# A change to a kernel

A Trainium2 kernel in raw Bass. Each change is traced through the code before it is run; then its result is given, and at the end why.

## The inputs

From the reference program:

~~~python
kernel_name = 'mk_decoder_postln_d2_seqx_r8_df1e29'
~~~

The reference program's inputs, by name, type and shape:

~~~text
x: float32 [1, 1024, 128]
ctx_1024: float32 [1, 6404, 128]
mask_BxS2_ik0: int32 [1, 6404]
L0_attn_W_qkv: float32 [384, 128]
L0_attn_W_out: float32 [128, 128]
L0_xattn_Wq: float32 [128, 128]
L0_xattn_bq: float32 [128]
L0_xattn_Wk: float32 [128, 128]
L0_xattn_bk: float32 [128]
L0_xattn_Wv: float32 [128, 128]
L0_xattn_bv: float32 [128]
L0_xattn_Wo: float32 [128, 128]
L0_xattn_bo: float32 [128]
L0_ffn_Wqkv: float32 [6, 128, 3072]
L0_ffn_q_scale: float32 [6, 64]
L0_ffn_k_scale: float32 [6, 64]
L0_ffn_Wo: float32 [6, 1024, 128]
L0_ffn_ln_g: float32 [6, 128]
L0_ffn_ln_b: float32 [6, 128]
L0_ffn_W1: float32 [6, 128, 682]
L0_ffn_b1: float32 [6, 682]
L0_ffn_W2: float32 [6, 341, 128]
L0_ffn_b2: float32 [6, 128]
L1_attn_qkv_w: float32 [384, 128]
L1_attn_q_norm_w: float32 [8]
L1_attn_q_norm_b: float32 [8]
L1_attn_k_norm_w: float32 [8]
L1_attn_k_norm_b: float32 [8]
L1_attn_proj_w: float32 [128, 128]
L1_attn_proj_b: float32 [128]
L1_xattn_Wq: float32 [128, 1024]
L1_xattn_Wk: float32 [128, 1024]
L1_xattn_Wv: float32 [128, 1024]
L1_xattn_Wo: float32 [1024, 128]
L1_xattn_bo: float32 [128]
L1_ffn_w_gate: float32 [384, 128]
L1_ffn_w_up: float32 [384, 128]
L1_ffn_w_down: float32 [128, 384]
~~~

## The kernel

This version passes the check below. Parts that the changes do not touch are left out, as marked.

~~~python
from contextlib import ExitStack
import numpy as np
import concourse.bass as bass
from concourse import mybir
F32 = mybir.dt.float32
F32R = mybir.dt.float32r
BF16 = mybir.dt.bfloat16
ALU = mybir.AluOpType
ACT = mybir.ActivationFunctionType
AX = mybir.AxisListType
P = 128
T = 1024
D = 128
NTOK = T // P
BANK = 512
EPS = 1e-5
MASKED = -1e30
KEYS = 6404
SMALL_HEADS = 16
SMALL_DIM = D // SMALL_HEADS
GROUP = 64
WIN = 32
LDIM = 64
LHEADS = 16
LINNER = LHEADS * LDIM
LPAIRS = LHEADS // 2
SPAN = P + WIN
HID = int(D * 4 * 2 / 3)
HCH = [(0, 128), (128, 128), (256, HID - 256)]
QDIM = 384
QBLOCK = 32
# ... lines 32 to 37 stand in the diff
        self.sems = []
        ctx.callback(self.clear_semaphores)
    def clear_semaphores(self):
        if self.sems:
            self.nc.clear_and_free_semaphores(self.sems)
            self.nc.all_engine_barrier()
    def sb(self, name, shape, dt=F32):
        return self.ctx.enter_context(self.nc.sbuf_tensor(f"{self.tag}_{name}", shape, dt))
    def ps(self, name, shape, dt=F32):
        return self.ctx.enter_context(self.nc.psum_tensor(f"{self.tag}_{name}", shape, dt))
    def sem(self, name):
        self.sems.append(self.nc.alloc_semaphore(f"{self.tag}_{name}"))
        return self.sems[-1]
class Norm:
    def __init__(self, s, name, z, out, ones, eps, psum, ready, ready_per, work=None):
        self.z, self.out, self.ones, self.eps, self.psum = z, out, ones, eps, psum
        self.ready, self.ready_per = ready, ready_per
        self.dev, self.sq = work or (s.sb(f"{name}_dev", [P, T]), s.sb(f"{name}_sq", [P, T]))
# ... lines 56 to 60 left out
        self.inv_done = s.sem(f"{name}_inv_done")
        self.gain_done = s.sem(f"{name}_gain_done")
        self.done = s.sem(f"{name}_done")
    def tensor(self, pe, i=None, c=1):
        pe.wait_ge(self.ready, at(i, self.ready_per, c))
        for h in range(2):
            last = pe.matmul(self.psum[:, h * BANK:(h + 1) * BANK], self.ones[:],
                             self.z[:, h * BANK:(h + 1) * BANK], start=True, stop=True)
        last.then_inc(self.mean_done, 1)
        pe.wait_ge(self.sq_done, at(i, 1, 1))
        for h in range(2):
            last = pe.matmul(self.psum[:, h * BANK:(h + 1) * BANK], self.ones[:],
                             self.sq[:, h * BANK:(h + 1) * BANK], start=True, stop=True)
        last.then_inc(self.var_done, 1)
    def vector(self, dve, i=None, gain=None, shift=None):
        dve.wait_ge(self.mean_done, at(i, 1, 1))
        dve.tensor_tensor(self.dev[:], self.z[:], self.psum[:], ALU.subtract).then_inc(self.dev_done, 1)
        dve.wait_ge(self.std_done, at(i, 1, 1))
        dve.reciprocal(self.sq[:], self.sq[:]).then_inc(self.inv_done, 1)
        dve.wait_ge(self.inv_done, at(i, 1, 1))
        if gain is None:
            dve.tensor_tensor(self.out[:], self.dev[:], self.sq[:], ALU.mult).then_inc(self.done, 1)
        else:
# ... lines 84 to 86 left out
            dve.tensor_scalar(self.out[:], self.dev[:], shift, None, ALU.add).then_inc(self.done, 1)
    def scalar(self, act, i=None):
        act.wait_ge(self.dev_done, at(i, 1, 1))
        act.activation(self.sq[:], self.dev[:], ACT.Square).then_inc(self.sq_done, 1)
        act.wait_ge(self.var_done, at(i, 1, 1))
        act.activation(self.sq[:], self.psum[:], ACT.Sqrt, bias=self.eps[:, 0:1]).then_inc(self.std_done, 1)
def load_stage(nc, A, g):
    with ExitStack() as ctx:
        s = Scope(nc, ctx, "load")
        loaded = s.sem("loaded")
        block = ctx.enter_context(nc.Block())
        @block.sync
        def _(sp):
            sp.dma_start(g.xT[:], A["xT"]).then_inc(loaded, 16)
            sp.dma_start(g.ident[:], A["ident"]).then_inc(loaded, 16)
            sp.wait_ge(loaded, 32)
        @block.vector
        def _(dve):
            dve.memset(g.mean_mat[:], 1.0 / D)
            dve.memset(g.eps[:], EPS)
def linear_attention_stage(nc, A, g):
    BUCKET = 64
    NB = T // BUCKET
    with ExitStack() as ctx:
# ... lines 111 to 120 left out
        sums = s.sb("sums", [P, NB, D + 1])
# ... lines 122 to 149 left out
        norm = Norm(s, "ln", z, g.xT, g.mean_mat, g.eps, norm_ps, z_done, 0)
        block = ctx.enter_context(nc.Block())
        heads = lambda ap: ap.rearrange("p (h e) -> p h e", e=SMALL_DIM)
        @block.sync
        def _(sp):
            sp.dma_start(w_qkv[:], A["W_qkvT"]).then_inc(loaded, 16)
            sp.dma_start(w_out[:], A["W_outT"]).then_inc(loaded, 16)
            sp.dma_start(same_head[:], A["same_head"]).then_inc(loaded, 16)
        @block.tensor
        def _(pe):
# ... lines 160 to 171 left out
            for n in range(NB):
                if n >= 2:
                    pe.wait_ge(sums_done, n - 1)
                lo = BUCKET * (n % 2)
# ... lines 176 to 257 left out
class Wide:
    def __init__(self, tag, keys, groups, heads, scale, q_src, k_src, v_src, biased, masked, ctx):
        self.tag, self.keys, self.groups, self.heads, self.scale = tag, keys, groups, heads, scale
        self.q_src, self.k_src, self.v_src = q_src, k_src, v_src
        self.biased, self.masked, self.ctx = biased, masked, ctx
def wide_attention_stage(nc, A, g, cfg):
    N, G, H = cfg.keys, cfg.groups, cfg.heads
    chunks = [(c, min(BANK, N - c)) for c in range(0, N, BANK)]
    wides = [(c, min(2 * BANK, N - c)) for c in range(0, N, 2 * BANK)]
    tiles = [(c, min(P, N - c)) for c in range(0, N, P)]
    vgroups = [tiles[c:c + 8] for c in range(0, len(tiles), 8)]
    NT, NCH, NW = len(tiles), len(chunks), len(wides)
    RING = NCH + len(vgroups)
    WCOLS = 2 * P + GROUP
    with ExitStack() as ctx:
        s = Scope(nc, ctx, cfg.tag)
        w = s.sb("w", [P, WCOLS + 2 + (GROUP if cfg.biased else 0)])
        w_o = s.sb("w_o", [P, P])
        bias_o = s.sb("bias_o", [P, 1])
        k_hl = s.sb("k_hl", [P, N], F32R)
        k_h1 = s.sb("k_h1", [P, N], F32R)
        v_h1 = s.sb("v_h1", [P, NT, P], F32R)
        v_l0 = s.sb("v_l0", [P, NT, P], F32R)
        q_hh = s.sb("q_hh", [P, T], F32R)
        q_lm = s.sb("q_lm", [P, T], F32R)
        p_full = s.sb("p_full", [P, 2, T])
        p_hi = s.sb("p_hi", [P, 2, T], F32R)
        p_lo = s.sb("p_lo", [P, 2, T], F32R)
        peaks = s.sb("peaks", [P, NTOK, NW])
        peak = s.sb("peak", [P, NTOK])
        inv = s.sb("inv", [GROUP, T])
# ... lines 289 to 302 left out
        acc = s.ps("acc", [P, T])
        aux = s.ps("aux", [P, T])
        pair = lambda j: score[:, 2 * (j % 2):2 * (j % 2) + 2, :]
        consts = s.sem("consts")
        ready = s.sem("ready")
        pool_set = s.sem("pool_set")
        w_loaded = s.sem("w_loaded")
# ... lines 310 to 314 left out
        hi_done = s.sem("hi_done")
# ... lines 316 to 323 left out
        s_ps = s.sem("s_ps")
        exp_done = s.sem("exp_done")
        lo_done = s.sem("lo_done")
        pv_done = s.sem("pv_done")
        inv_done = s.sem("inv_done")
        o_link = s.sem("o_link")
        o_done = s.sem("o_done")
        y_ps = s.sem("y_ps")
        y_sum = s.sem("y_sum")
        o_clear = s.sem("o_clear")
        norm = Norm(s, "ln", y, g.xT, g.mean_mat, g.eps, aux, y_sum, 0,
                    work=(p_full[:, 0, :], p_full[:, 1, :]))
        if cfg.ctx:
            ctxT = s.sb("ctxT", [P, N])
            ctx_loaded = s.sem("ctx_loaded")
            cfg.k_src = cfg.v_src = ctxT
        block = ctx.enter_context(nc.Block())
# ... lines 341 to 496 left out
        def _(pool):
            cells = ((k_h1[GROUP:P, :], 0.0), (v_l0[:, :, GROUP:P], 0.0), (v_h1[:, :, GROUP:P], 1.0),
                     (q_lm[GROUP:P, :], 0.0), (w_o[GROUP:P, :], 0.0), (k_h1[GROUP:GROUP + 1, :], 1.0))
            for n, (ap, value) in enumerate(cells):
                if n:
                    pool.wait_ge(pool_set, n)
                pool.memset(ap.bitcast(F32), value).then_inc(pool_set, 1)
            pool.wait_ge(pool_set, len(cells))
            pool.sem_inc(ready, 1)
# ... lines 506 to 603 left out
def masked_attention_stage(nc, A, g):
    NCH = A["mask_rows"].shape[0]
    G, H = D // GROUP, GROUP // SMALL_DIM
    HEADS = G * H
    NT = BANK // P
    TILES = HEADS * NT
    SCALE = SMALL_DIM ** -0.5
    with ExitStack() as outer:
        s = Scope(nc, outer, "msk")
        w = s.sb("w", [P, G, 2 * P + GROUP + 2 + GROUP])
        w_o = s.sb("w_o", [P, G, D])
        bias_o = s.sb("bias_o", [P, 1])
# ... lines 616 to 618 left out
        q_lm = s.sb("q_lm", [P, G, T], F32R)
        q_head = s.sb("q_head", [P, 2, T], F32R)
        top = s.sb("top", [P, NTOK, HEADS])
# ... lines 622 to 624 left out
        cols = lambda h: slice(h * BANK, (h + 1) * BANK)
# ... lines 626 to 629 left out
            consts = s.sb("consts", [NCH, 2 * NCH + 2])
# ... lines 631 to 641 left out
            def _(sp):
                for to, src in ((mask[:], A["mask_rows"]), (consts[:], A["chunk_consts"]),
                                (w[:], A["L0_xattn_w"].rearrange("o p n -> p o n")),
                                (w_o[0:GROUP], A["L0_xattn_wo"].rearrange("o p n -> p o n")),
                                (bias_o[:], A["L0_xattn_bo"]), (head_rows[:], A["head_rows"]),
                                (peak_rows[:], A["peak_rows"])):
                    sp.dma_start(to, src).then_inc(loaded, 16)
# ... lines 649 to 662 left out
            def _(act):
                for n in range(G):
                    act.wait_ge(q_done, n + 1)
                    act.activation(q_hi[:, n, :], q_ps[:, n, :], ACT.Identity, bias=w[:, n, BK - 1:BK])\
                       .then_inc(hi_done, 1)
            @block.gpsimd
            def _(pool):
                pool.memset(q_lm[GROUP:P, :, :].bitcast(F32), 0.0)
                pool.memset(w_o[GROUP:P, :, :], 0.0)
# ... lines 672 to 698 left out
        with ExitStack() as ctx:
            s = Scope(nc, ctx, "mx")
            keys = s.sb("keys", [P, BANK])
            k_hl = s.sb("k_hl", [P, G, BANK], F32R)
# ... lines 703 to 705 left out
            part = s.sb("part", [P, 2, NTOK])
            k_ps = s.ps("k_ps", [P, G, BANK])
            sc = s.ps("sc", [P, 2, 2, BANK])
# ... lines 709 to 713 left out
            def _(sp):
                with sp.Fori(0, count(sp)) as a:
                    c, start = chunk(sp, a)
                    sp.wait_ge(S["lo_done"], a * (G + 1) + 1)
                    sp.dma_start(keys[:], A["ctxT"][:, bass.ds(start, BANK)]).then_inc(S["loaded"], 16)
                    sp.dma_start(m_int[:], A["mask_rows"][bass.ds(c, 1), :]).then_inc(S["loaded"], 16)
# ... lines 720 to 741 left out
            def _(act):
                with act.Fori(0, count(act)) as a:
                    for n in range(G):
                        act.wait_ge(S["k_done"], a * G + (n + 1))
                        act.activation(k_hl[:, n, :], k_ps[:, n, :], ACT.Identity, bias=w[:, n, BK:BK + 1])\
                           .then_inc(S["hi_done"], 1)
# ... lines 748 to 750 left out
                dve.sem_inc(S["lo_done"], 1)
# ... lines 752 to 780 left out
        with ExitStack() as ctx:
            s = Scope(nc, ctx, "pv")
            keys = s.sb("keys", [P, BANK])
            k_hl = s.sb("k_hl", [P, G, BANK], F32R)
            k_h1 = s.sb("k_h1", [P, G, BANK], F32R)
            v_full = s.sb("v_full", [P, G, NT, GROUP])
            v_h1 = s.sb("v_h1", [P, G, NT, P], F32R)
            v_l0 = s.sb("v_l0", [P, G, NT, P], F32R)
# ... lines 789 to 791 left out
            p_full = s.sb("p_full", [P, 2, T])
            p_hi = s.sb("p_hi", [P, 2, T], F32R)
            p_lo = s.sb("p_lo", [P, 2, T], F32R)
            sums = s.sb("sums", [P, G, T])
            o = s.sb("o", [P, G, T])
            y = s.sb("y", [P, T])
            sc = s.ps("sc", [P, 4, BANK])
            acc = s.ps("acc", [P, 2, T])
# ... lines 800 to 803 left out
            norm = Norm(s, "ln", y, g.xT, g.mean_mat, g.eps, sc[:, 0:2, :].rearrange("p a b -> p (a b)"),
# ... lines 805 to 807 left out
            def _(sp):
                with sp.Fori(0, count(sp)) as a:
                    c, start = chunk(sp, a)
                    sp.wait_ge(S["proj_done"], a * (2 * G) + 1)
                    sp.dma_start(keys[:], A["ctxT"][:, bass.ds(start, BANK)]).then_inc(S["loaded"], 16)
                    sp.dma_start(m_int[:], A["mask_cols"][:, bass.ds(c * NT, NT)]).then_inc(S["loaded"], 16)
            @block.tensor
            def _(pe):
# ... lines 816 to 822 left out
                with pe.Fori(0, count(pe)) as a:
# ... lines 824 to 829 left out
                    for n in range(G):
                        for j in range(NT):
                            last = pe.matmul(sc[:, G + n, j * GROUP:(j + 1) * GROUP], keys[:, j * P:(j + 1) * P],
                                             w[:, n, 2 * P:2 * P + GROUP], start=True, stop=True,
                                             skip_group_check=True)
                        last.then_inc(S["proj_ps"], 1)
                    pe.wait_ge(S["proj_done"], a * (2 * G) + (2 * G + 1))
                    for x in range(TILES + 1):
                        hd, j = x // NT, x % NT
                        if x < TILES:
# ... lines 840 to 843 left out
                            key = slice(j * P, (j + 1) * P)
# ... lines 845 to 850 left out
                        if x >= 1:
# ... lines 852 to 856 left out
                            for h in range(2):
                                to = acc[:, hd % 2, cols(h)]
# ... lines 859 to 873 left out
            def _(act):
# ... lines 875 to 878 left out
                act.sem_inc(S["exp_done"], 1)
                with act.Fori(0, count(act)) as a:
                    for n in range(G):
                        act.wait_ge(S["proj_ps"], a * (2 * G) + (n + 1))
                        act.activation(k_hl[:, n, :], sc[:, n, :], ACT.Identity, bias=w[:, n, BK:BK + 1])\
                           .then_inc(S["hi_done"], 1)
                    for n in range(G):
                        act.wait_ge(S["vf_done"], a * G + (n + 1))
                        act.activation(v_h1[:, n, :, 0:GROUP], v_full[:, n, :, :], ACT.Identity)\
                           .then_inc(S["hi_done"], 1)
                    for x in range(TILES):
                        act.wait_ge(S["s_ps"], a * TILES + (x + 1))
                        if x >= 2:
                            act.wait_ge(S["pv_done"], a * TILES + (x - 1))
                        src = sc[:, 2 * (x % 2):2 * (x % 2) + 2, :]
# ... lines 894 to 896 left out
                        last.then_inc(S["exp_done"], 1)
                norm.scalar(act)
            @block.gpsimd
            def _(pool):
                cells = ((k_h1[GROUP:P], 0.0), (v_l0[:, :, :, GROUP:P], 0.0), (v_h1[:, :, :, GROUP:P], 1.0),
                         (k_h1[GROUP:GROUP + H], 1.0))
                for n, (ap, value) in enumerate(cells):
                    if n:
                        pool.wait_ge(S["pool_set"], n)
                    pool.memset(ap.bitcast(F32), value).then_inc(S["pool_set"], 1)
                pool.wait_ge(S["pool_set"], len(cells))
                pool.sem_inc(S["set_up"], 1)
            @block.vector
            def _(dve):
                dve.memset(sums[:], 0.0)
                dve.memset(o[:], 0.0).then_inc(S["set_up"], 1)
                dve.wait_ge(S["set_up"], 2)
                dve.wait_ge(S["top_row"], G)
                dve.sem_inc(S["proj_done"], 1)
                dve.sem_inc(S["acc_free"], 1)
                with dve.Fori(0, count(dve)) as a:
                    dve.wait_ge(S["loaded"], a * 32 + 32)
                    dve.tensor_scalar(m_key[:], m_int[:], 0.0, -3e38, ALU.is_equal, ALU.mult)
                    def head_queries(hd):
                        if hd >= 2:
                            dve.wait_ge(S["s_ps"], a * TILES + NT * (hd - 1))
# ... lines 923 to 926 left out
                    for n in range(G):
                        dve.wait_ge(S["hi_done"], a * (2 * G) + (n + 1))
                        dve.tensor_copy(k_h1[0:GROUP, n, :], k_hl[0:GROUP, n, :])
                        dve.scalar_tensor_tensor(out=k_hl[GROUP:P, n, :], in0=sc[GROUP:P, n, :],
                                                 scalar=w[GROUP:P, n, BK:BK + 1], in1=k_hl[GROUP:P, n, :],
                                                 op0=ALU.add, op1=ALU.subtract).then_inc(S["proj_done"], 1)
                    for n in range(G):
                        dve.wait_ge(S["proj_ps"], a * (2 * G) + (G + n + 1))
                        dve.tensor_tensor(v_full[:, n, :, :],
                                          sc[:, G + n, 0:NT * GROUP].rearrange("p (t e) -> p t e", e=GROUP),
                                          w[:, n, BV:BV + GROUP].unsqueeze(1).to_broadcast([P, NT, GROUP]), ALU.add)\
                           .then_inc(S["vf_done"], 1)
                    head_queries(0)
                    for n in range(G):
                        dve.wait_ge(S["hi_done"], a * (2 * G) + (G + n + 1))
                        dve.tensor_tensor(v_l0[:, n, :, 0:GROUP], v_full[:, n, :, :], v_h1[:, n, :, 0:GROUP],
                                          ALU.subtract).then_inc(S["proj_done"], 1)
                    def evacuate(hd):
                        dve.wait_ge(S["pv_done"], a * TILES + NT * (hd + 1))
                        dve.wait_ge(S["acc_free"], a * HEADS + (hd + 1))
                        dve.scalar_tensor_tensor(out=sums[:, hd // H, :], in0=acc[:, hd % 2, :],
                                                 scalar=head_rows[:, hd % H:hd % H + 1], in1=sums[:, hd // H, :],
                                                 op0=ALU.mult, op1=ALU.add).then_inc(S["acc_free"], 1)
                    for hd in range(HEADS):
                        if hd + 1 < HEADS:
                            head_queries(hd + 1)
                        for j in range(NT):
                            x = hd * NT + j
                            dve.wait_ge(S["exp_done"], a * TILES + (x + 2))
                            if x >= 2:
                                dve.wait_ge(S["pv_done"], a * TILES + (x - 1))
                            dve.tensor_tensor(p_lo[:, x % 2, :], p_full[:, x % 2, :], p_hi[:, x % 2, :],
                                              ALU.subtract).then_inc(S["lo_done"], 1)
# ... lines 960 to 963 left out
                inv = (y[0:GROUP, :], p_full[0:GROUP, 0, :])
                for n in range(G):
                    last = dve.reciprocal(inv[n], sums[GROUP:P, n, :])
                last.then_inc(S["inv_done"], 1)
                dve.wait_ge(S["inv_done"], 1)
                for n in range(G):
                    last = dve.tensor_tensor(o[0:GROUP, n, :], sums[0:GROUP, n, :],
                                             inv[n], ALU.mult)
                last.then_inc(S["o_done"], 1)
                dve.wait_ge(S["o_done"], 1)
                dve.wait_ge(S["y_ps"], 1)
# ... lines 975 to 980 stand in the diff
        s = Scope(nc, ctx, "pre")
        w_qk = s.sb("w_qk", [P, 2 * D])
        gain = s.sb("gain", [P, 2 * D])
        shift = s.sb("shift", [P, 2 * D])
        qk = s.sb("qk", [P, NTOK, 2 * D])
        sq = s.sb("sq", [P, NTOK, 2 * D])
        mean = s.sb("mean", [P, NTOK * HD])
        std = s.sb("std", [P, NTOK * HD])
        kmean = s.sb("kmean", [P, 1])
        qk_ps = s.ps("qk_ps", [P, 4, BANK])
        tr_ps = s.ps("tr_ps", [P, 2 * T])
# ... lines 992 to 1000 left out
        block = ctx.enter_context(nc.Block())
        heads = lambda ap: ap.rearrange("p t (h e) -> p (t h) e", e=SMALL_DIM)
        spread = lambda ap: ap.unsqueeze(2).to_broadcast([P, NTOK * HD, SMALL_DIM])
        @block.sync
        def _(sp):
            sp.dma_start(w_qk[:], A["L1_w_qkT"]).then_inc(loaded, 16)
            sp.dma_start(gain[:], A["L1_gain"]).then_inc(loaded, 16)
            sp.dma_start(shift[:], A["L1_shift"]).then_inc(loaded, 16)
        @block.tensor
        def _(pe):
            pe.wait_ge(loaded, 48)
            for t in range(NTOK):
                pe.matmul(qk_ps[:, t // 2, (t % 2) * 2 * D:(t % 2 + 1) * 2 * D], g.xT[:, t * P:(t + 1) * P],
                          w_qk[:], start=True, stop=True, skip_group_check=True).then_inc(qk_done, 1)
            pe.wait_ge(normed, 1)
            for a in range(2):
                for t in range(NTOK):
                    last = pe.transpose(tr_ps[:, a * T + t * P:a * T + (t + 1) * P], qk[:, t, a * D:(a + 1) * D],
                                        g.ident[:])
                last.then_inc(tr_done, 1)
        @block.scalar
        def _(act):
            act.wait_ge(dev_done, 1)
            act.activation(sq[:], qk[:], ACT.Square).then_inc(sq_done, 1)
            act.wait_ge(var_done, 1)
            act.activation(std[:], std[:], ACT.Sqrt, bias=g.eps[:, 0:1], scale=1.0 / SMALL_DIM).then_inc(std_done, 1)
        @block.vector
        def _(dve):
# ... lines 1029 to 1034 left out
            src = qk_ps[:].rearrange("p a (b h e) -> p (a b h) e", b=2, e=SMALL_DIM)
            linked(dve.tensor_reduce(mean[:], src, AX.X, ALU.add))
            linked(dve.tensor_scalar(mean[:], mean[:], 1.0 / SMALL_DIM, None, ALU.mult))
            dve.tensor_tensor(heads(qk[:]), src, spread(mean[:]), ALU.subtract).then_inc(dev_done, 1)
            dve.wait_ge(sq_done, 1)
            dve.tensor_reduce(std[:], heads(sq[:]), AX.X, ALU.add).then_inc(var_done, 1)
# ... lines 1041 to 1053 left out
def local_stage(nc, A, g):
    L = A["L0_ffn_w"].shape[0]
    with ExitStack() as ctx:
        s = Scope(nc, ctx, "loc")
        w_qkv = s.sb("w_qkv", [P, 3 * LINNER])
        w_o = s.sb("w_o", [P, LPAIRS, D])
# ... lines 1060 to 1088 left out
        sc = s.ps("sc", [P, 2, BANK])
# ... lines 1090 to 1093 left out
        S = {n: s.sem(n) for n in names}
        norm_in = s.sem("norm_in")
        norm = Norm(s, "ln", xs[:, WIN:WIN + T], xn, g.mean_mat, g.eps, sc[:].rearrange("p a b -> p (a b)"),
# ... lines 1097 to 1103 left out
        block = ctx.enter_context(nc.Block())
        @block.sync
        def _(sp):
            sp.dma_start(rope[:], A["rope"]).then_inc(S["consts"], 16)
            sp.dma_start(band[:], A["band"]).then_inc(S["consts"], 16)
            with sp.Fori(0, L) as i:
                sp.wait_ge(S["w_free"], i)
                for to, name, view in ((w_qkv, "L0_ffn_w", "o p n -> (o p) n"), (w_1, "L0_ffn_w1", "o p n -> (o p) n"),
                                       (w_o, "L0_ffn_wo", "o p c n -> (o p) c n"),
                                       (w_2, "L0_ffn_w2", "o p c n -> (o p) c n"),
                                       (vec, "L0_ffn_vec", "o p n -> (o p) n"),
                                       (scales, "L0_ffn_scales", "o p c n -> (o p) c n")):
                    src = A[name][bass.ds(i, 1)]
                    sp.dma_start(to[:], src.rearrange(view)).then_inc(S["w_loaded"], 16)
        NDMA = 6
        def items():
# ... lines 1120 to 1207 left out
        def _(act):
            act.wait_ge(S["setup"], 4)
            with act.Fori(0, L) as i:
                for t in range(NTOK):
# ... lines 1212 to 1233 left out
                    for b in range(2):
                        x = TR * t + 2 + b
                        act.wait_ge(S["tr_ps"], i * (TR * NTOK) + (x + 1))
                        for odd in range(2):
                            rows = slice(64 * odd, 64 * odd + 64)
                            keys = tr[rows, x % 2, :].rearrange("p (c q) -> p c q", q=P)
# ... lines 1240 to 1376 left out
def quantised_stage(nc, A, g):
    NQ = QDIM // P
    with ExitStack() as ctx:
# ... lines 1380 to 1385 left out
        up = s.sb("up", [P, NQ, T])
        gate = s.sb("gate", [P, NQ, T])
        sig = s.sb("sig", [P, NQ, T])
        part = s.sb("part", [P, 2])
        top = s.sb("top", [P, 1])
        step = s.sb("step", [P, 2])
# ... lines 1392 to 1396 left out
        S = {n: s.sem(n) for n in names}
        norm = Norm(s, "ln", z, x, g.mean_mat, g.eps, big[:, 0, :], S["z_done"], 0)
        block = ctx.enter_context(nc.Block())
        @block.sync
        def _(sp):
            for n, name in enumerate(("q_gate", "q_up", "q_down")):
                sp.dma_start(raw[:, n * QDIM:(n + 1) * QDIM], A[name]).then_inc(S["loaded"], 16)
            sp.wait_ge(norm.done, 1)
            sp.dma_start(A["outT"], x[:]).then_inc(S["stored"], 16)
            sp.wait_ge(S["stored"], 16)
# ... lines 1407 to 1433 left out
        def _(act):
            for n in range(3):
                act.wait_ge(S["tr_ps"], n + 1)
                act.activation(wT[:, n * NQ:(n + 1) * NQ, :],
                               tr[:, 0:NQ * P].rearrange("p (c o) -> p c o", o=P), ACT.Copy).then_inc(S["wT_done"], 1)
            act.wait_ge(S["sig_in"], 1)
            act.activation(sig[:], gate[:], ACT.Sigmoid).then_inc(S["sig_done"], 1)
            norm.scalar(act)
        @block.gpsimd
        def _(pool):
            for n in range(5):
                pool.wait_ge(S["top_in"], n + 1)
                pool.partition_all_reduce(top[:], part[:, 0:1], P, bass.bass_isa.ReduceOp.max)\
                    .then_inc(S["top_done"], 1)
        @block.vector
        def _(dve):
# ... lines 1450 to 1460 left out
            def act_qdq(src, dst, axis):
# ... lines 1462 to 1465 left out
                dve.tensor_tensor(part[:, 0:1], part[:, 0:1], part[:, 1:2], ALU.max).then_inc(S["top_in"], 1)
                dve.wait_ge(S["top_done"], n_top[0])
# ... lines 1468 to 1484 left out
            dve.memset(part[:, 1:2], 0.0).then_inc(S["x_done"], 1)
            dve.wait_ge(S["up_ps"], 1)
            linked(dve.tensor_copy(up[:], big[:]))
            dve.memset(part[:, 1:2], 0.0).then_inc(S["up_read"], 1)
# ... lines 1489 to 1491 left out
            act_qdq(gate[:], gate[:], AX.XY)
            dve.memset(part[:, 1:2], 0.0).then_inc(S["sig_in"], 1)
# ... lines 1494 to 1497 left out
            act_qdq(gate[:], gate[:], AX.XY)
            linked(dve.tensor_tensor(gate[:], gate[:], up[:], ALU.mult))
            act_qdq(gate[:], gate[:], AX.XY)
            dve.memset(part[:, 1:2], 0.0).then_inc(S["o_done"], 1)
            dve.wait_ge(S["y_ps"], 1)
            dve.tensor_tensor(z[:], g.xT[:], tr[:], ALU.add).then_inc(S["z_done"], 1)
            norm.vector(dve)
class Globals:
    pass
def decoder(nc, A, stages):
    with ExitStack() as ctx:
        g = Globals()
        s = Scope(nc, ctx, "all")
        g.xT = s.sb("xT", [P, T])
        g.ident = s.sb("ident", [P, P])
        g.mean_mat = s.sb("mean_mat", [P, P])
        g.eps = s.sb("eps", [P, 1])
        keys = KEYS
# ... lines 1516 to 1520 left out
        if "C" in stages:
            local_stage(nc, A, g)
        if "D" in stages:
            with ExitStack() as inner:
                s = Scope(nc, inner, "mid")
                g.qnT = s.sb("qnT", [P, T])
                g.knT = s.sb("knT", [P, T])
                small_heads_prologue(nc, A, g)
# ... lines 1529 to 1536 stand in the diff
            with ExitStack() as inner:
                s = Scope(nc, inner, "dump")
                stored = s.sem("stored")
                block = inner.enter_context(nc.Block())
                @block.sync
                def _(sp):
                    sp.dma_start(A["outT"], g.xT[:]).then_inc(stored, 16)
                    sp.wait_ge(stored, 16)
def layouts(x):
    x = {k: np.asarray(v) for k, v in x.items()}
    a = {}
    a["xT"] = x["x"][0].T
    keys = x["mask_BxS2_ik0"].shape[1]
    padded = -(-keys // BANK) * BANK
    a["ctxT"] = np.zeros((D, padded), np.float32)
    a["ctxT"][:, :keys] = x["ctx_1024"][0].T
    mask = np.zeros(padded, np.int32)
    mask[:keys] = x["mask_BxS2_ik0"][0]
# ... lines 1555 to 1559 left out
    a["ident"] = np.eye(P, dtype=np.float32)
# ... lines 1561 to 1567 left out
    def groups(n, wq, wk, wv, wo, extra=()):
        cols = lambda w, i: w[:, i * GROUP:(i + 1) * GROUP]
        packed = [np.concatenate([cols(wq, i), cols(wq, i), cols(wk, i), cols(wk, i), cols(wv, i)]
                                 + [e(i) for e in extra], axis=1) for i in range(n)]
        return np.stack(packed), wo.reshape(n, GROUP, D)
# ... lines 1573 to 1575 left out
    a["L0_xattn_w"], a["L0_xattn_wo"] = groups(
        2, x["L0_xattn_Wq"], x["L0_xattn_Wk"], x["L0_xattn_Wv"], x["L0_xattn_Wo"],
        (lambda i: twice(bq, i), lambda i: twice(bk, i), lambda i: np.tile(bv[i * GROUP:(i + 1) * GROUP], (P, 1))))
    a["L0_xattn_bo"] = col(x["L0_xattn_bo"])
    zero2 = (lambda i: np.zeros((P, 2), np.float32),)
    eye = np.eye(D, dtype=np.float32)
    qkv = x["L1_attn_qkv_w"].T
    a["L1_attn_w"], a["L1_attn_wo"] = groups(2, eye, eye, qkv[:, 2 * D:], x["L1_attn_proj_w"].T, zero2)
    a["L1_attn_bo"] = col(x["L1_attn_proj_b"])
# ... lines 1585 to 1592 stand in the diff
    t = np.arange(T, dtype=np.float32)
    freqs = (t[:, None] * inv_freq[None, :]).astype(np.float32)
    freqs = np.concatenate([freqs, freqs], -1)
    base = ((half + np.float32(0.4 * LDIM)) / np.float32(1.4 * LDIM)).astype(np.float32)
    power = ((t - T // 2) / (WIN // 2)).astype(np.float32)
    scale = (base[None, :] ** power[:, None]).astype(np.float32)
    scale = np.concatenate([scale, scale], -1)
    sign = np.where(np.arange(LDIM) < LDIM // 2, np.float32(-1), np.float32(1))
    cos, sin = np.cos(freqs), np.sin(freqs) * sign
    inv = np.float32(1.0) / scale
    tables = np.stack([cos * scale, sin * scale, cos * inv, sin * inv]).astype(np.float32)
    a["rope"] = tables.reshape(4, NTOK, P, LDIM).transpose(2, 0, 1, 3)
# ... lines 1605 to 1614 left out
    for n, (lo, m) in enumerate(HCH):
        w2[:, 0:m, n, :] = x["L0_ffn_W2"][:, lo:lo + m, :]
        vec[:, 0:m, n] = x["L0_ffn_b1"][:, lo:lo + m]
        vec[:, 0:m, 3 + n] = x["L0_ffn_b1"][:, HID + lo:HID + lo + m]
    for n, name in enumerate(("ln_g", "ln_b", "b2")):
# ... lines 1620 to 1629 left out
    return {k: np.ascontiguousarray(v) for k, v in a.items()}
def kernel(**inputs):
# ... lines 1632 to 1635 left out
    A = {k: nc.dram_tensor(f"in_{k}", v.shape, mybir.dt.from_np(v.dtype), kind="ExternalInput").ap()
         for k, v in arrays.items()}
    A["outT"] = nc.dram_tensor("outT", (D, T), F32, kind="ExternalOutput").ap()
# ... lines 1639 to 1641 left out
~~~

## The check

Each version is built for the chip and then run in the instruction-level simulator with its race detector on. The run must end, and the outputs must be finite and agree with the reference within bounds. A version can fail by a data race, a semaphore race, a deadlock, NaN or inf, wrong values, a read of memory that it has not written, or a refusal by the build. The simulator fills memory that was never written with NaN and refuses most reads of bytes that still belong to an earlier tile. The race detector takes semaphore waits and drains, with what follows from them, as order. Queue order serves between TensorE's matmuls and transposes, except in the row-tile case below; on another engine it does not order a compute instruction's write after an earlier compute instruction's read, whatever the distance. It also counts as data races, when nothing orders them, two engines on one PSUM bank and 32-partition quadrant, reads included; two matmuls from different row tiles of one tiling mode into one bank and quadrant; and two Pool instructions in which different Q7 cores both read or both write the same 16 partitions, the cores being counted from each operand's start partition. A wait on an engine's compute instruction covers its earlier compute instructions. Most reads of SBUF or PSUM bytes last written under another tensor's name are refused, padding included.

## Change 1, to the kernel above

~~~diff
--- before.py
+++ after.py
@@ -32,6 +32,14 @@
 ROUND = 1.5 * 2.0 ** 23
 def at(i, per, c):
     return c if i is None else i * per + c
+def runs(tiles):
+    out = []
+    for n, (_, size) in enumerate(tiles):
+        if out and out[-1][0] == size:
+            out[-1] = (size, out[-1][1], n + 1)
+        else:
+            out.append((size, n, n + 1))
+    return out
 class Scope:
     def __init__(self, nc, ctx, tag):
         self.nc, self.ctx, self.tag = nc, ctx, tag
@@ -975,6 +983,325 @@
                 dve.scalar_tensor_tensor(out=y[:], in0=acc[:, 0, :], scalar=bias_o[:, 0:1], in1=g.xT[:],
                                          op0=ALU.add, op1=ALU.add).then_inc(S["z_done"], 1)
                 norm.vector(dve)
+def context_attention_stage(nc, A, g):
+    N, G = KEYS, D * 8 // GROUP
+    chunks = [(c, min(BANK, N - c)) for c in range(0, N, BANK)]
+    tiles = [(c, min(P, N - c)) for c in range(0, N, P)]
+    NT, NCH, PER = len(tiles), len(chunks), BANK // P
+    SCALE = GROUP ** -0.5
+    chunk_tiles = [tiles[PER * c:PER * c + PER] for c in range(NCH)]
+    def schedule(sums, fills):
+        steps = [[] for _ in range(NT + 10)]
+        if fills:
+            steps[2] += [("Q", 0, 0)]
+            steps[3] += [("Q", 1, 0)]
+            for c in range(NCH):
+                at_step = PER * c + PER
+                steps[at_step] += [("K", c, 0)]
+                steps[at_step + 1] += [("M", c, 0), ("M", c, 1)]
+                steps[at_step + 2] += [("V", c, 0), ("M", c, 2), ("M", c, 3)]
+                steps[at_step + 3] += [("M", c, 4), ("M", c, 5)]
+                steps[at_step + 4] = [("M", c, 6), ("M", c, 7)] + steps[at_step + 4]
+        if sums:
+            steps[NT + 3] += [("U", 0, 0)]
+            steps[NT + 5] += [("I", 0, 0), ("I", 1, 0)]
+        if fills:
+            steps[NT + 6] += [("T", 0, 0), ("T", 1, 0)]
+        if sums:
+            steps[NT + 7] += [("Y", 0, 0), ("Y", 1, 0)]
+        x, out = 0, []
+        for step in steps:
+            out.append([(x + n, *item) for n, item in enumerate(step)])
+            x += len(step)
+        return out, x
+    parts = [(False, True), (True, True), (True, False)]
+    tables = [schedule(*p) for p in parts]
+    X0, X1 = tables[0][1], tables[1][1]
+    HI = 2 + 2 * NCH
+    LOOPS = G - 1
+    with ExitStack() as ctx:
+        s = Scope(nc, ctx, "ctx")
+        ctxT = s.sb("ctxT", [P, N])
+        w = s.sb("w", [P, 3 * P])
+        w_o = s.sb("w_o", [P, P])
+        bias_o = s.sb("bias_o", [P, 1])
+        k_hl = s.sb("k_hl", [P, N], F32R)
+        k_h1 = s.sb("k_h1", [P, N], F32R)
+        v_h1 = s.sb("v_h1", [P, NT, P], F32R)
+        v_l0 = s.sb("v_l0", [P, NT, P], F32R)
+        next_hh = s.sb("next_hh", [P, T], F32R)
+        next_lo = s.sb("next_lo", [GROUP, T], F32R)
+        q_hh = s.sb("q_hh", [P, T], F32R)
+        q_lm = s.sb("q_lm", [P, T], F32R)
+        p_full = s.sb("p_full", [P, 2, T])
+        p_hi = s.sb("p_hi", [P, 2, T], F32R)
+        p_lo = s.sb("p_lo", [P, 2, T], F32R)
+        part = s.sb("part", [P, 2, NTOK])
+        top = s.sb("top", [P, NTOK])
+        one = s.sb("one", [P, 1])
+        whole = s.sb("whole", [P, T])
+        inv = s.sb("inv", [P, NTOK])
+        o = s.sb("o", [P, T])
+        y = s.sb("y", [P, T])
+        sc = s.ps("sc", [P, 4, BANK])
+        acc = s.ps("acc", [P, T])
+        ring = s.ps("ring", [P, 2, BANK])
+        names = ("consts", "set_up", "pool_set", "w_loaded", "wo_loaded", "ctx_loaded", "ring_ps", "ring_free",
+                 "hi_done", "part_done", "top_done", "inv_done", "q_copied", "s_ps", "exp_hi_done", "exp_done",
+                 "lo_done", "pv_hi_done", "pv_lo_done", "acc_copied", "y_ps", "y_sum")
+        S = {n: s.sem(n) for n in names}
+        norm = Norm(s, "ln", y, g.xT, g.mean_mat, g.eps, acc, S["y_sum"], 0,
+                    work=(p_full[:, 0, :], p_full[:, 1, :]))
+        block = ctx.enter_context(nc.Block())
+        cols = lambda h: slice(h * BANK, (h + 1) * BANK)
+        def run(eng, body):
+            body(None, *parts[0], tables[0][0], 0, 0)
+            with eng.Fori(0, LOOPS) as i:
+                body(i, *parts[1], tables[1][0], X0, 0)
+            body(None, *parts[2], tables[2][0], X0 + LOOPS * X1, LOOPS)
+        def turn(i, per, before, c):
+            return before + c if i is None else i * per + (before + c)
+        @block.sync
+        def _(sp):
+            sp.dma_start(w[:], A["L1_xattn_w"][0]).then_inc(S["w_loaded"], 16)
+            for c, width in chunks:
+                sp.dma_start(ctxT[:, c:c + width], A["ctxT"][:, c:c + width]).then_inc(S["ctx_loaded"], 16)
+                if c == 0:
+                    sp.dma_start(bias_o[:], A["L1_xattn_bo"]).then_inc(S["consts"], 16)
+                    sp.dma_start(w_o[0:GROUP, :], A["L1_xattn_wo"][0]).then_inc(S["wo_loaded"], 16)
+                if c < 11 * BANK:
+                    sp.wait_ge(S["ctx_loaded"], 16 * (c // BANK + 1))
+            with sp.Fori(0, LOOPS) as i:
+                sp.wait_ge(S["q_copied"], i + 1)
+                sp.dma_start(w[:], A["L1_xattn_w"][bass.ds(i + 1, 1), :, :].rearrange("o p n -> (o p) n"))\
+                  .then_inc(S["w_loaded"], 16)
+                sp.wait_ge(S["y_ps"], i + 1)
+                sp.dma_start(w_o[0:GROUP, :], A["L1_xattn_wo"][bass.ds(i + 1, 1), :, :].rearrange("o p n -> (o p) n"))\
+                  .then_inc(S["wo_loaded"], 16)
+        @block.tensor
+        def _(pe):
+            pe.wait_ge(S["set_up"], 2)
+            def body(i, sums, fills, steps, x0, h0):
+                n = lambda per, c: turn(i, per, h0 * per, c)
+                r = lambda x: turn(i, X1, x0, x)
+                if sums:
+                    pe.wait_ge(S["q_copied"], n(1, 1))
+                for j, items in enumerate(steps):
+                    if sums and j < NT:
+                        c, size = tiles[j]
+                        if j >= 2:
+                            pe.wait_ge(S["exp_done"], n(NT, j - 1))
+                        for h in range(2):
+                            to = sc[0:size, 2 * (j % 2) + h, :]
+                            pe.matmul(to, k_hl[:, c:c + size], q_hh[:, cols(h)], start=True, stop=False)
+                            last = pe.matmul(to, k_h1[:, c:c + size], q_lm[:, cols(h)], start=False, stop=True)
+                        last.then_inc(S["s_ps"], 1)
+                    if sums and 2 <= j < NT + 2:
+                        t = j - 2
+                        c, size = tiles[t]
+                        pe.wait_ge(S["lo_done"], n(NT, t + 1))
+                        for h in range(2):
+                            last = pe.matmul(acc[:, cols(h)], v_h1[0:size, t, :], p_lo[0:size, t % 2, cols(h)],
+                                             start=False, stop=(t == NT - 1), skip_group_check=True)
+                        last.then_inc(S["pv_lo_done"], 1)
+                    if sums and 1 <= j < NT + 1:
+                        t = j - 1
+                        c, size = tiles[t]
+                        pe.wait_ge(S["exp_hi_done"], n(NT, t + 1))
+                        for h in range(2):
+                            pe.matmul(acc[:, cols(h)], v_h1[0:size, t, :], p_hi[0:size, t % 2, cols(h)],
+                                      start=(t == 0), stop=False, skip_group_check=True)
+                            last = pe.matmul(acc[:, cols(h)], v_l0[0:size, t, :], p_hi[0:size, t % 2, cols(h)],
+                                             start=False, stop=False, skip_group_check=True)
+                        last.then_inc(S["pv_hi_done"], 1)
+                    for x, kind, c, t in items:
+                        b = (x0 + x) % 2
+                        if x0 + x >= 2:
+                            pe.wait_ge(S["ring_free"], r(x - 1))
+                        if kind == "Q":
+                            if c == 0:
+                                pe.wait_ge(S["w_loaded"], turn(i, 16, 0 if i is None else 16, 16))
+                            last = pe.matmul(ring[:, b, :], w[:, 0:P], g.xT[:, cols(c)], start=True, stop=True)
+                        elif kind == "K":
+                            lo, width = chunks[c]
+                            if i is None:
+                                pe.wait_ge(S["ctx_loaded"], 16 * min(c + 1, 12) if c < 12 else 16 * NCH)
+                            last = pe.matmul(ring[:, b, 0:width], w[:, P:2 * P], ctxT[:, lo:lo + width],
+                                             start=True, stop=True)
+                        elif kind == "V":
+                            for m, (lo, size) in enumerate(chunk_tiles[c]):
+                                last = pe.matmul(ring[0:size, b, m * P:(m + 1) * P], ctxT[:, lo:lo + size],
+                                                 w[:, 2 * P:3 * P], start=True, stop=True, skip_group_check=True)
+                        elif kind == "M":
+                            lo, width = chunks[c]
+                            if t == 0:
+                                pe.wait_ge(S["ring_free"], r(x))
+                            last = pe.matmul(ring[:, b, 0:width], next_hh[:, t * P:(t + 1) * P],
+                                             k_hl[:, lo:lo + width], start=True, stop=True)
+                        elif kind == "T":
+                            if c == 0:
+                                pe.wait_ge(S["top_done"], turn(i, NCH, 0 if i is None else NCH, NCH))
+                            for m in range(4):
+                                last = pe.matmul(ring[:, b, m * P:(m + 1) * P],
+                                                 top[:, 4 * c + m:4 * c + m + 1].to_broadcast([P, P]), g.ident[:],
+                                                 start=True, stop=True, skip_group_check=True)
+                        elif kind == "U":
+                            pe.wait_ge(S["acc_copied"], n(1, 1))
+                            for m in range(NTOK):
+                                last = pe.matmul(ring[:, b, m:m + 1], whole[GROUP:GROUP + 1, m * P:(m + 1) * P],
+                                                 one[GROUP:GROUP + 1, :], start=True, stop=True,
+                                                 skip_group_check=True)
+                        elif kind == "I":
+                            if c == 0:
+                                pe.wait_ge(S["inv_done"], n(1, 1))
+                            for m in range(4):
+                                last = pe.matmul(ring[:, b, m * P:(m + 1) * P],
+                                                 inv[:, 4 * c + m:4 * c + m + 1].to_broadcast([P, P]), g.ident[:],
+                                                 start=True, stop=True, skip_group_check=True)
+                        elif kind == "Y":
+                            if c == 0:
+                                pe.wait_ge(S["wo_loaded"], n(16, 16))
+                                pe.wait_ge(S["ring_free"], r(x))
+                            last = pe.matmul(ring[:, b, :], w_o[:], o[:, cols(c)], start=True, stop=True)
+                            if c == 1:
+                                last.then_inc(S["y_ps"], 1)
+                                last = None
+                        if last is None:
+                            pe.wait_ge(S["y_ps"], n(1, 1))
+                            pe.sem_inc(S["ring_ps"], 1)
+                        else:
+                            last.then_inc(S["ring_ps"], 1)
+            run(pe, body)
+            norm.tensor(pe, c=2 * G + 1)
+        @block.scalar
+        def _(act):
+            act.wait_ge(S["set_up"], 2)
+            def body(i, sums, fills, steps, x0, h0):
+                n = lambda per, c: turn(i, per, h0 * per, c)
+                r = lambda x: turn(i, X1, x0, x)
+                for j, items in enumerate(steps):
+                    if sums and j < NT:
+                        c, size = tiles[j]
+                        src = sc[0:size, 2 * (j % 2):2 * (j % 2) + 2, :]
+                        act.wait_ge(S["s_ps"], n(NT, j + 1))
+                        if j >= 2:
+                            act.wait_ge(S["pv_hi_done"], n(NT, j - 1))
+                            act.wait_ge(S["lo_done"], n(NT, j - 1))
+                        for to, sem in ((p_hi, "exp_hi_done"), (p_full, "exp_done")):
+                            act.activation(to[0:size, j % 2, :].rearrange("p (a b) -> p a b", a=2), src, ACT.Exp,
+                                           scale=SCALE).then_inc(S[sem], 1)
+                    if sums and j == NT + 1:
+                        act.wait_ge(S["pv_lo_done"], n(NT, NT))
+                        act.activation(whole[:], acc[:], ACT.Copy).then_inc(S["acc_copied"], 1)
+                    for x, kind, c, t in items:
+                        b = (x0 + x) % 2
+                        if kind in "QKV":
+                            act.wait_ge(S["ring_ps"], r(x + 1))
+                        if kind == "Q":
+                            act.activation(next_hh[:, cols(c)], ring[:, b, :], ACT.Copy).then_inc(S["hi_done"], 1)
+                        elif kind == "K":
+                            lo, width = chunks[c]
+                            act.activation(k_hl[:, lo:lo + width], ring[:, b, 0:width], ACT.Copy)\
+                               .then_inc(S["hi_done"], 1)
+                        elif kind == "V":
+                            for size, lo, hi in runs(chunk_tiles[c]):
+                                src = ring[0:size, b, lo * P:hi * P].rearrange("p (t e) -> p t e", e=P)
+                                last = act.activation(v_h1[0:size, PER * c + lo:PER * c + hi, 0:GROUP],
+                                                      src[:, :, 0:GROUP], ACT.Copy)
+                            last.then_inc(S["hi_done"], 1)
+                        elif kind == "T" and c == 0:
+                            act.wait_ge(S["ring_ps"], r(x + 1))
+                            act.activation(q_hh[:], next_hh[:], ACT.Copy)
+                            act.activation(q_lm[0:GROUP, :], next_lo[:], ACT.Copy).then_inc(S["q_copied"], 1)
+            run(act, body)
+            norm.scalar(act)
+        @block.gpsimd
+        def _(pool):
+            cells = ((k_h1[GROUP:P, :], 0.0), (k_h1[GROUP:GROUP + 1, :], 1.0), (v_l0[:, :, GROUP:P], 0.0),
+                     (v_h1[:, :, GROUP:P], 1.0), (q_lm[GROUP:P, :], 0.0), (w_o[GROUP:P, :], 0.0))
+            for n, (ap, value) in enumerate(cells):
+                if n:
+                    pool.wait_ge(S["pool_set"], n)
+                pool.memset(ap.bitcast(F32), value).then_inc(S["pool_set"], 1)
+            pool.wait_ge(S["pool_set"], len(cells))
+            pool.sem_inc(S["set_up"], 1)
+        @block.vector
+        def _(dve):
+            dve.memset(one[:], 1.0)
+            dve.memset(o[:], 0.0).then_inc(S["set_up"], 1)
+            dve.wait_ge(S["set_up"], 2)
+            dve.wait_ge(S["consts"], 16)
+            dve.tensor_scalar(y[:], g.xT[:], bias_o[:, 0:1], None, ALU.add).then_inc(S["y_sum"], 1)
+            def body(i, sums, fills, steps, x0, h0):
+                n = lambda per, c: turn(i, per, h0 * per, c)
+                r = lambda x: turn(i, X1, x0, x)
+                fill = lambda per, c: turn(i, per, 0 if i is None else per, c)
+                hi = 0
+                for j, items in enumerate(steps):
+                    for x, kind, c, t in items:
+                        b = (x0 + x) % 2
+                        if kind in "QKV":
+                            hi += 1
+                            dve.wait_ge(S["hi_done"], fill(HI, hi))
+                        else:
+                            dve.wait_ge(S["ring_ps"], r(x + 1))
+                        if kind == "Q":
+                            last = dve.tensor_tensor(next_lo[:, cols(c)], ring[0:GROUP, b, :],
+                                                     next_hh[0:GROUP, cols(c)], ALU.subtract)
+                        elif kind == "K":
+                            lo, width = chunks[c]
+                            key = slice(lo, lo + width)
+                            dve.tensor_copy(k_h1[0:GROUP, key], k_hl[0:GROUP, key])
+                            last = dve.tensor_tensor(k_hl[GROUP:P, key], ring[GROUP:P, b, 0:width],
+                                                     k_hl[GROUP:P, key], ALU.subtract)
+                        elif kind == "V":
+                            for size, lo, up in runs(chunk_tiles[c]):
+                                src = ring[0:size, b, lo * P:up * P].rearrange("p (t e) -> p t e", e=P)
+                                at_tile = slice(PER * c + lo, PER * c + up)
+                                last = dve.tensor_tensor(v_l0[0:size, at_tile, 0:GROUP], src[:, :, 0:GROUP],
+                                                         v_h1[0:size, at_tile, 0:GROUP], ALU.subtract)
+                        elif kind == "M":
+                            width = chunks[c][1]
+                            if t == 0 and c >= 2:
+                                dve.wait_ge(S["top_done"], fill(NCH, c - 1))
+                            last = dve.tensor_reduce(part[:, c % 2, t:t + 1], ring[:, b, 0:width], AX.X, ALU.max)
+                        elif kind == "T":
+                            last = dve.tensor_scalar(q_lm[GROUP:GROUP + 1, cols(c)], ring[GROUP:GROUP + 1, b, :],
+                                                     -1.0, None, ALU.mult)
+                        elif kind == "U":
+                            dve.reciprocal(inv[:], ring[:, b, 0:NTOK]).then_inc(S["inv_done"], 1)
+                            dve.wait_ge(S["inv_done"], n(1, 1))
+                            dve.sem_inc(S["ring_free"], 1)
+                            last = None
+                        elif kind == "I":
+                            last = dve.tensor_tensor(o[0:GROUP, cols(c)], whole[0:GROUP, cols(c)],
+                                                     ring[0:GROUP, b, :], ALU.mult)
+                        elif kind == "Y":
+                            dve.wait_ge(S["y_sum"], n(2, 1 + c))
+                            dve.tensor_tensor(y[:, cols(c)], y[:, cols(c)], ring[:, b, :], ALU.add)\
+                               .then_inc(S["y_sum"], 1)
+                            dve.wait_ge(S["y_sum"], n(2, 2 + c))
+                            dve.sem_inc(S["ring_free"], 1)
+                            last = None
+                        if last is not None:
+                            last.then_inc(S["ring_free"], 1)
+                        if kind == "M" and t == NTOK - 1:
+                            dve.wait_ge(S["ring_free"], r(x + 1))
+                            if c == 0:
+                                last = dve.tensor_copy(top[:], part[:, 0, :])
+                            else:
+                                dve.wait_ge(S["top_done"], fill(NCH, c))
+                                last = dve.tensor_tensor(top[:], top[:], part[:, c % 2, :], ALU.max)
+                            last.then_inc(S["top_done"], 1)
+                    if sums and j < NT:
+                        c, size = tiles[j]
+                        dve.wait_ge(S["exp_done"], n(NT, j + 1))
+                        if j >= 2:
+                            dve.wait_ge(S["pv_lo_done"], n(NT, j - 1))
+                        dve.tensor_tensor(p_lo[0:size, j % 2, :], p_full[0:size, j % 2, :], p_hi[0:size, j % 2, :],
+                                          ALU.subtract).then_inc(S["lo_done"], 1)
+            run(dve, body)
+            norm.vector(dve)
 def small_heads_prologue(nc, A, g):
     HD = SMALL_HEADS * 2
     with ExitStack() as ctx:
@@ -1529,8 +1856,7 @@
                 wide_attention_stage(nc, A, g, Wide("L1_attn", T, 2, 8, SMALL_DIM ** -0.5, g.qnT, g.knT, g.xT,
                                                     biased=False, masked=False, ctx=False))
         if "E" in stages:
-            wide_attention_stage(nc, A, g, Wide("L1_xattn", keys, 16, 1, GROUP ** -0.5, g.xT, None, None,
-                                                biased=False, masked=False, ctx=True))
+            context_attention_stage(nc, A, g)
         if "F" in stages:
             quantised_stage(nc, A, g)
         else:
@@ -1585,8 +1911,9 @@
     a["L1_w_qkT"] = qkv[:, :2 * D]
     for name, kind in (("L1_gain", "w"), ("L1_shift", "b")):
         a[name] = np.tile(np.concatenate([np.tile(x[f"L1_attn_{n}_norm_{kind}"], SMALL_HEADS) for n in "qk"]), (P, 1))
-    a["L1_xattn_w"], a["L1_xattn_wo"] = groups(16, x["L1_xattn_Wq"], x["L1_xattn_Wk"], x["L1_xattn_Wv"],
-                                               x["L1_xattn_Wo"], zero2)
+    a["L1_xattn_w"], a["L1_xattn_wo"] = groups(
+        16, x["L1_xattn_Wq"], x["L1_xattn_Wk"], x["L1_xattn_Wv"], x["L1_xattn_Wo"],
+        (lambda i: x["L1_xattn_Wv"][:, i * GROUP:(i + 1) * GROUP],))
     a["L1_xattn_bo"] = col(x["L1_xattn_bo"])
     half = np.arange(0, LDIM, 2, dtype=np.float32)
     inv_freq = (np.float32(1.0) / np.float32(10000.0) ** (half / np.float32(LDIM))).astype(np.float32)
~~~

### Trace

1. The hunks, in the diff's order.
   - `runs` groups equal-sized tiles.
   - `context_attention_stage` is new. It has a `schedule` of ring items, a prologue, 15 loop trips and an epilogue. Its buffers include `ctxT`, `k_hl`, `k_h1`, `v_h1`, `v_l0`, `next_*`, `q_*`, `p_*`, `part`, `top`, `whole`, `inv`, `o` and `y`. Its PSUM is `sc`, `acc` and `ring`, with 22 semaphores plus the norm's.
   - Stage E calls it.
   - `L1_xattn_w` now packs Wq, Wq, Wk, Wk, Wv, Wv, which is 384 columns.

2. Space. N = 6404 gives NT = 51 (last tile 4 keys) and NCH = 13 (last width 260).
   - `ctxT`, `k_hl` and `k_h1` take 3 × 25616 bytes, and the two `v` buffers 2 × 26112.
   - With the rest the stage takes 184504 bytes, and the globals add 5124. About 190 kB lies well under 208 KiB.
   - PSUM is 4 + 2 + 2 = 8 banks. It fits exactly.
   - `w` is 3·128 = 384 columns, matching the packing.

3. Do the items of one head overwrite keys still in use?
   - K for chunk c sits at step 4c+4. Scores of tile 4c+3 are issued at step 4c+3, so the `ring_ps` increment of K follows them on the TensorE queue. ACT waits `r(x + 1)` before writing `k_hl`.
   - V sits at step 4c+6. The last `p_lo` product of tile 4c+3 is at step 4c+5.
   - Last chunk: K at 52, V at 54, final `p_lo` product at 52. These orders hold.

4. Probability slots and banks.
   - Scores of tile j wait `exp_done` ≥ j−1, which both reads of tile j−2 precede.
   - ACT waits `pv_hi_done` and `lo_done` ≥ j−1 before reusing `p_hi` and `p_full`. DVE waits `pv_lo_done` ≥ j−1 before `p_lo`.
   - `acc` opens with `start=(t == 0)` at step 1, closes at step 52, and is copied after `pv_lo_done` 51. The next head's start follows U's wait on `acc_copied`. ACT and DVE never share a ring bank at once: DVE waits `hi_done` on Q, K and V, and ACT only waits on T without reading it.

5. The `part` and `top` reuse. M of chunk c ≥ 2 waits `top_done` ≥ c−1. Across trips, PE's T waits `top_done` 13, and DVE's T waits the resulting `ring_ps`, so the last reads are done before chunk 0 of the next head. Closed by `pe.wait_ge(S["top_done"], ...)`.

6. Operands. The U matmul takes `whole[GROUP:GROUP + 1, ...]` against `one[GROUP:GROUP + 1, :]`, both at partition 64. V's 4-row tile is written and read with `0:size`. Pool's cells on `k_h1` are chained by `pool_set`, so the 1.0 row lands after the zeros.

7. Context DMAs. SP issues 13 loads on one semaphore and waits `16 * (c // BANK + 1)` only `if c < 11 * BANK`. Run by hand:
   - Index 0 is issued, then 16 is awaited. Index 5 is issued, then 96 is awaited. Index 10 is issued, then 176 is awaited.
   - Index 11 is issued. 11·512 < 11·512 is false, so no wait follows. Index 12 is issued at once.
   
   Indices 11 and 12 are therefore in flight together, both adding 16 to `ctx_loaded` above 176.

8. What does PE await? `16 * min(c + 1, 12) if c < 12 else 16 * NCH`.
   - c = 0 waits 16, and c = 10 waits 176. Each has a single load that can reach it.
   - c = 11 waits 192, and c = 12 waits 208.
   
   Can 192 be reached without load 11? The value 176 is fixed, and the next 16 may come from load 12, or from parts of both. The Trainium skill's DMA page says that completion is not FIFO per issuing engine, and that two DMAs in flight on one semaphore can let an intermediate wait pass before the earlier has landed. Load 12's shape (128 × 260) is smaller than load 11's (128 × 512).
   
   Does another PE wait cover it? Before K of chunk 11 (prologue step 48) PE waits `ring_free`, which comes from DVE, and DVE waits nothing on `ctx_loaded`. SP's later waits are `q_copied` and `y_ps`. Nothing closes the question. The wait for 192 can be met by either increment, and the K matmul then reads `ctxT[:, 5632:6144]`.

9. The remaining handoff is `q_lm` row 64, the negated maximum. DVE writes it in T0 and T1, each signalled by `ring_free`. PE's next head waits only `q_copied`, which ACT raises after waiting `ring_ps` of T0.
   - In loop trips Y0 comes after T1 and waits `ring_free, r(x)`, which counts T1. That head is ordered.
   - In the prologue there is no Y. T1 waits `r(x - 1)`, which covers items before T0 only.
   - Loop trip 0, j = 0 then reads `q_lm[:, cols(h)]`, row 64 included, with no wait on DVE's T writes. The first ring wait of that trip is at step 2, after scores 0 to 2.
   
   This is a second fault, an unordered write and read, met after prologue step 57.

10. Weights and norm. SP reloads `w` after `q_copied` i+1, by which time T's `ring_ps` covers V's reads. `w_o` reloads after `y_ps`. `y_sum` reaches 1 + 32 = 33, equal to `2 * G + 1`.

11. Ranking. The ambiguous wait on `ctx_loaded` 192 comes at prologue step 48 and is structural on every schedule. The `q_lm` race at the entry of loop trip 0 comes later and belongs to another class. The forecast is a semaphore race first. A data race is the alternative if the checker reports through memory rather than through the wait.

Verdict before the run: it fails with a semaphore race (chance of passing: 6 in 100).

### Result

The version failed with a semaphore race.

~~~text
SemaphoreRace: PE (I-9074) waits for semaphore $105 ctx_ctx_loaded >= 192, which can be met by SP (I-8768) (incremented it to 192) and also by SP (I-8769) (incremented it to 208): on hardware the wait may pass after either.
~~~

## Trying a fix

Step 8: SP's I-8768 and I-8769 are the loads at indices 11 and 12, and either satisfies PE's I-9074, `ctx_loaded` >= 192. The repair must land index 11 before issuing 12. Step 9's separate `q_lm` fault needs PE to await the preceding `ring_free` total.

~~~diff
--- before.py
+++ after.py
@@ -1070,5 +1070,5 @@
                     sp.dma_start(bias_o[:], A["L1_xattn_bo"]).then_inc(S["consts"], 16)
                     sp.dma_start(w_o[0:GROUP, :], A["L1_xattn_wo"][0]).then_inc(S["wo_loaded"], 16)
-                if c < 11 * BANK:
+                if c < 12 * BANK:
                     sp.wait_ge(S["ctx_loaded"], 16 * (c // BANK + 1))
             with sp.Fori(0, LOOPS) as i:
@@ -1087,4 +1087,5 @@
                 if sums:
                     pe.wait_ge(S["q_copied"], n(1, 1))
+                    pe.wait_ge(S["ring_free"], r(0))
                 for j, items in enumerate(steps):
                     if sums and j < NT:
~~~

SP now waits for 192 before the load that makes 208. `r(0)` counts every earlier ring item, so both T writes precede the scores. A loop trip has 139 items, an odd number, so its last and the next trip's first share bank 0; the new wait orders that reuse too. DVE finishes those items without the next head, so no deadlock is expected. No space is added; a further hidden fault is the remaining risk. Chance of passing: 86 in 100.

The patched version passed the check.

The run confirms that both edits together pass; the patched version was not run on a chip, and the `ring_free` wait was not tested alone. The patch cures the fault, giving up the overlap of loads 11 and 12 and, in later heads, that of the first scores with the `Y` additions. "The repair must land index 11 before issuing 12" is too strong: PE could await 208 for chunk 11. So is "needs PE to await": ACT could await the `ring_free` of both T items before it raises `q_copied`.

## Why change 1 failed

An increment that a wait did not count is safe when it is ordered after that wait, or after the increments that the wait counted. The uncounted load had neither order. The Trainium skill's DMA page gives the reason on a chip: loads in flight on one semaphore finish in no fixed order. Nothing protected these lines before, since the change brought them in.

The hazard is real on a chip: PE could read `ctxT[:, 5632:6144]` before it has landed. Chunk 11 is projected only at prologue step 48, but no line guarantees that the loads have finished by then (not run).

The trace in hindsight. The forecast was right, and steps 7 and 8 decided it.

The second fault, in step 9, is not reported by the failing run. Recounted, it stands: loop trip 0 issues scores 0 to 2 after waiting only ACT's semaphores (`q_copied`, and before score 2 also `exp_hi_done` and `exp_done`), while DVE may still be writing row 64 of `q_lm`. The patched version does not have it: `pe.wait_ge(S["ring_free"], r(0))` asks for X0 at trip 0, which counts both T items. How the failing version would have been reported on that point was not run.

The reuse of bank 0 between trips, which the forecast of the try also names, was already ordered: at step 2 PE waits `lo_done` for tile 0 before its first ring item, and DVE raises it after the last `Y` of the trip before.

To carry over. When several equal increments share one semaphore, take each value that a consumer awaits: every increment that the wait does not count must be ordered after that wait, or after the increments that it counts. A wait for the final total leaves none uncounted. Where a guard in a loop makes the order, evaluate it at the last indices too.
